# A change to a kernel

A Trainium2 kernel in Tile. Each change is traced through the code before it is run; then its result is given, and at the end why.

## The inputs

The reference program's inputs, by name, type and shape:

~~~text
x: float32 [8, 256, 256]
ctx_1024: float32 [8, 77, 256]
fside_BxS2_0: float32 [8, 77]
mask_BxS2_bk0: bool [8, 77]
g_xattn: float32 [4]
g_ffn: float32 [4]
L0_xattn_Wq: float32 [256, 256]
L0_xattn_bq: float32 [256]
L0_xattn_Wk: float32 [256, 256]
L0_xattn_bk: float32 [256]
L0_xattn_Wv: float32 [256, 256]
L0_xattn_bv: float32 [256]
L0_ffn_gate_w: float32 [8, 256]
L0_ffn_gate_bias: float32 [8]
L0_ffn_w1: float32 [8, 256, 256]
L0_ffn_w3: float32 [8, 256, 256]
L0_ffn_w2: float32 [8, 256, 256]
L0_ffn_sw1: float32 [512, 256]
L0_ffn_sw3: float32 [512, 256]
L0_ffn_sw2: float32 [256, 512]
L1_xattn_Wq: float32 [256, 256]
L1_xattn_Wk: float32 [256, 256]
L1_xattn_Wv: float32 [256, 256]
L1_xattn_Wo: float32 [256, 256]
L1_ffn_centroids: float32 [8, 256]
L1_ffn_ln_g: float32 [8, 256]
L1_ffn_ln_b: float32 [8, 256]
L1_ffn_w1: float32 [8, 256, 1024]
L1_ffn_b1: float32 [8, 1024]
L1_ffn_w2: float32 [8, 1024, 256]
L1_ffn_b2: float32 [8, 256]
L2_xattn_ln_x_g: float32 [256]
L2_xattn_ln_x_b: float32 [256]
L2_xattn_ln_l_g: float32 [256]
L2_xattn_ln_l_b: float32 [256]
L2_xattn_q_gamma: float32 [64]
L2_xattn_k_gamma: float32 [64]
L2_xattn_W_q: float32 [256, 256]
L2_xattn_W_kv: float32 [256, 512]
L2_xattn_W_out: float32 [256, 256]
L2_xattn_b_out: float32 [256]
L2_ffn_Ws1: float32 [256, 128]
L2_ffn_Ws2: float32 [128, 256]
L2_ffn_W1: float32 [8, 256, 128]
L2_ffn_W2: float32 [8, 128, 256]
L2_ffn_Wr: float32 [256, 8]
L3_xattn_Wq: float32 [256, 256]
L3_xattn_bq: float32 [256]
L3_xattn_Wkv: float32 [256, 512]
L3_xattn_bkv: float32 [512]
L3_xattn_Wp: float32 [256, 256]
L3_xattn_bp: float32 [256]
L3_ffn_Wg: float32 [256, 8]
L3_ffn_bg: float32 [8]
L3_ffn_We: float32 [8, 256, 256]
L3_ffn_be: float32 [8, 256]
~~~

## The kernel

This version passes the check below. Parts that the changes do not touch are left out, as marked.

~~~python
from contextlib import ExitStack
import concourse.bass as bass
import concourse.tile as tile
from concourse import mybir
from concourse.bass_types import dram_disjoint_views
from concourse.masks import make_identity
from concourse._compat import with_exitstack
F32 = mybir.dt.float32
AF = mybir.ActivationFunctionType
ALU = mybir.AluOpType
AX = mybir.AxisListType
P = 128
B, S, S2, D = 8, 256, 77, 256
NT = B * S // P
NB = 4
TB = NT // NB
E = 8
EPS = 1e-5
NEG = -3.0e38
CAP = 384
SLOTS = E * CAP
FAR = 16384.0
TILES0 = (2 * B * S - E) // P + E + 1
COLS = {}
# ... lines 25 to 32 left out
NCOLS = _n
ROWS = {}
# ... lines 35 to 41 left out
NROWS = _n
def skewed(works):
    live = []
    works = iter(works)
    more = True
    while more or live:
        new = next(works, None) if more else None
        if new is None:
            more = False
        else:
            live[:0] = new if isinstance(new, list) else [new]
        for w in list(live):
            if next(w, "end") == "end":
                live.remove(w)
def rounds_later(n, work):
    for _ in range(n):
        yield
    yield from work
@with_exitstack
def tile_gated_blocks(ctx: ExitStack, tc: tile.TileContext, a, out):
    nc = tc.nc
    const = ctx.enter_context(tc.tile_pool(name="const", bufs=1))
    wpool = ctx.enter_context(tc.tile_pool(name="w", bufs=2))
    act = ctx.enter_context(tc.tile_pool(name="act", bufs=2))
    small = ctx.enter_context(tc.tile_pool(name="small", bufs=4))
    ps2 = ctx.enter_context(tc.tile_pool(name="ps2", bufs=2, space=bass.MemoryType.PSUM))
    ps1 = ctx.enter_context(tc.tile_pool(name="ps1", bufs=4, space=bass.MemoryType.PSUM))
    def two_banks(name):
        return ps2.tile([P, 2, 512], F32, tag="two", name=name)
    def one_bank(name):
        return ps1.tile([P, 512], F32, tag="one", name=name)
    x = [const.tile([P, D], F32, tag=f"x{t}", name=f"x{t}") for t in range(NT)]
    x_in = a["x"].rearrange("b (s p) d -> (b s) p d", p=P)
    x_out = out.rearrange("b (s p) d -> (b s) p d", p=P)
    rows = const.tile([P, NROWS], F32, tag="rows", name="rows")
    nc.sync.dma_start(out=rows, in_=a["rows"].partition_broadcast(P))
    for t in range(TB):
        nc.sync.dma_start(out=x[t], in_=x_in[t])
    cols = const.tile([P, NCOLS], F32, tag="cols", name="cols")
    nc.sync.dma_start(out=cols, in_=a["cols"])
    ctxT = const.tile([P, 2, B * S2], F32, tag="ctxT", name="ctxT")
    nc.sync.dma_start(out=ctxT, in_=a["ctxT"])
    wexp = wpool.tile([P, 8192], F32, tag="wexp", bufs=1, name="wexp")
    def load_attn_weights(layer):
        w = wpool.tile([P, 2, 1024], F32, tag="wattn", bufs=1, name=f"wattn{layer}")
        src = a[f"wattn{layer}"]
        nc.sync.dma_start(out=w[:, :, : src.shape[2]], in_=src)
        return w
    wattn0 = load_attn_weights(0)
    for t in range(TB, NT):
        nc.sync.dma_start(out=x[t], in_=x_in[t])
    gatew = const.tile([P, 4, 2, E], F32, tag="gatew", name="gatew")
    nc.sync.dma_start(out=gatew, in_=a["gatew"])
    ebias = const.tile([E, D], F32, tag="ebias", name="ebias")
    nc.sync.dma_start(out=ebias, in_=a["ebias"])
    ident = const.tile([P, P], F32, tag="ident", name="ident")
    make_identity(nc, ident)
    eps = const.tile([P, 1], F32, tag="eps", name="eps")
    nc.gpsimd.memset(eps, EPS)
    eps2 = const.tile([P, 1], F32, tag="eps2", name="eps2")
    nc.gpsimd.memset(eps2, EPS * EPS)
    desc = const.tile([P, 1, E], F32, tag="desc", name="desc")
    for e in range(E):
        nc.gpsimd.memset(desc[:, :, e : e + 1], float(E - e))
    head8 = const.tile([P, 8], F32, tag="head8", name="head8")
# ... lines 107 to 115 left out
    head4 = const.tile([P, 4], F32, tag="head4", name="head4")
# ... lines 117 to 119 left out
    ones_f = act.tile([P, P], F32, tag="sq", name="ones_f")
    nc.gpsimd.memset(ones_f, 1.0)
    ones = const.tile([P, P], BF16, tag="ones", name="ones")
# ... lines 123 to 127 left out
    before = const.tile([P, P], BF16, tag="before", name="before")
    nc.gpsimd.tensor_copy(before, ones_f)
    first_place = const.tile([P, 1, E], F32, tag="first_place", name="first_place")
    for e in range(E):
        nc.gpsimd.memset(first_place[:, :, e : e + 1], float(e * CAP))
    numbers = const.tile([P, TILES0, 1], F32, tag="numbers", name="numbers")
    for i in range(TILES0):
        nc.gpsimd.memset(numbers[:, i : i + 1, :], float(i))
    up_to = const.tile([P, E, E], F32, tag="up_to", name="up_to")
# ... lines 137 to 139 left out
    dram = ctx.enter_context(tc.tile_pool(name="dram", bufs=1, space=bass.MemoryType.DRAM))
    sorted_in = dram.tile([SLOTS, D], F32, tag="sorted_in", name="sorted_in")
    sorted_out = dram.tile([SLOTS + 1, D], F32, tag="sorted_out", name="sorted_out")
    scattered = dram_disjoint_views(sorted_in[:, :], NT)
    plain_in = dram.tile([NT * P, D], F32, tag="plain_in", name="plain_in")
    zeros = act.tile([P, 1, D], F32, tag="sq", name="zeros")
    nc.gpsimd.memset(zeros, 0.0)
    sorted0_in = dram.tile([TILES0 * P, D], F32, tag="sorted0_in", name="sorted0_in")
    sorted0_out = dram.tile([TILES0 * P, D], F32, tag="sorted0_out", name="sorted0_out")
    scattered0 = dram_disjoint_views(sorted0_in[:, :], 2 * NT)
    w0up = wexp
    for e in range(0, E, 2):
        nc.sync.dma_start(
            out=w0up[:, e * 1024 : (e + 2) * 1024], in_=a["w0up"][:, e * 1024 : (e + 2) * 1024]
        )
    w0down = act.tile([P, E * 512], F32, tag="h", name="w0down")
    shared0 = [act.tile([P, 1024], F32, tag="vl", name=f"shared0_{i}") for i in range(2)]
    shared0 += [act.tile([P, 512], F32, tag="oT", name=f"shared0_{i}") for i in (2, 3)]
    off = 0
    for w in shared0:
        nc.sync.dma_start(out=w, in_=a["w0s"][:, off : off + w.shape[1]])
        off += w.shape[1]
    nc.sync.dma_start(out=w0down, in_=a["w0down"])
    for rows_, n in ((sorted0_in, TILES0), (sorted_in, SLOTS // P)):
        nc.sync.dma_start(
            out=rows_.rearrange("(n p) d -> p n d", p=P), in_=zeros.to_broadcast([P, n, D])
        )
    nc.sync.dma_start(out=sorted_out[SLOTS : SLOTS + 1, :], in_=zeros[:1, 0, :])
    def col(name, i=0, n=P):
        return cols[:n, COLS[name] + i : COLS[name] + i + 1]
    def row(name, n=P):
        lo, hi = ROWS[name]
        return rows[:n, lo:hi]
    th = const.tile([P, 8], F32, tag="th", name="th")
    nc.scalar.activation(th, row("g"), AF.Tanh)
    def add_scaled(t, y, scale):
        nc.vector.scalar_tensor_tensor(x[t], y, scale, x[t], ALU.mult, ALU.add)
    def moments(src, n, np_=P, name=""):
        mv = small.tile([P, 8, 2], F32, tag="mv", name=f"mv{name}")
        for j in range(n):
            st = small.tile([P, 6], F32, tag="st", name=f"st{name}_{j}")
            nc.vector.bn_stats(st[:np_], src(j))
            nc.vector.bn_aggr(mv[:np_, j, :], st[:np_])
        return mv
    def scales(mv, n, np_=P, times=1, name=""):
        sd = small.tile([P, 8], F32, tag="sd", name=f"sd{name}")
        add, scale = (eps, 1.0) if times == 1 else (eps2, 1.0 + EPS)
        nc.scalar.activation(
            sd[:np_, :n], mv[:np_, :n, 1], AF.Sqrt, bias=add[:np_], scale=scale
        )
        rs = small.tile([P, 8], F32, tag="rs", name=f"rs{name}")
        nc.vector.reciprocal(rs[:np_, :n], sd[:np_, :n])
        return rs
    def normalize(src, dst, n, np_=P, times=1, name=""):
        mv = moments(src, n, np_, name)
        rs = scales(mv, n, np_, times, name)
        for j in range(n):
            nc.vector.tensor_scalar(
                dst(j), src(j), mv[:np_, j, 0:1], rs[:np_, j : j + 1], ALU.subtract, ALU.mult
            )
        return mv, rs
    def norm_block(blk, name, times=1):
        xn = act.tile([P, TB, D], F32, tag="xn", name=f"xn_{name}_{blk}")
        normalize(
            lambda j: x[blk * TB + j], lambda j: xn[:, j, :], TB, P, times, f"{name}_{blk}"
        )
        return xn
    def transposed(src, name):
        pt = two_banks(f"pt_{name}")
        for c in range(2):
            for j in range(TB):
                nc.tensor.transpose(
                    pt[:, c, j * P : (j + 1) * P], src[:, j, c * P : (c + 1) * P], ident
                )
        return pt
    def to_features(xn, name):
        pt = transposed(xn, name)
        xT = act.tile([P, 2, 512], F32, tag="xT", bufs=4, name=f"xT_{name}")
        nc.scalar.copy(xT[:, 0, :], pt[:, 0, :])
        nc.vector.tensor_copy(xT[:, 1, :], pt[:, 1, :])
        return xT
    def context_keys(w, bias, name):
        kT = act.tile([P, 2, B * S2], F32, tag="kT", bufs=1, name=f"kT_{name}")
        half = B * S2 // 2
        for c in range(2):
            pk = two_banks(f"pk_{name}_{c}")
            for n in range(2):
                for dc in range(2):
                    nc.tensor.matmul(
                        pk[:, n, :half],
                        w[:, dc, 256 + c * P : 256 + (c + 1) * P],
                        ctxT[:, dc, n * half : (n + 1) * half],
# ... lines 232 to 235 left out
            if bias is None:
                nc.vector.tensor_copy(dst, pk[:, :, :half])
            else:
                nc.vector.tensor_scalar(dst, pk[:, :, :half], col(bias, c), None, ALU.add)
        return kT
    def context_values(w, bias, heads, name):
        hd = D // heads
        v = act.tile([S2, B, heads, hd + 1], F32, tag="v", bufs=1, name=f"v_{name}")
# ... lines 244 to 262 left out
    def queries(w, xT, finish, name):
        qT = act.tile([P, 2, 512], F32, tag="features", bufs=3, name=f"qT_{name}")
        pq = two_banks(f"pq_{name}")
        for c in range(2):
            for dc in range(2):
                nc.tensor.matmul(
                    pq[:, c, :], w[:, dc, c * P : (c + 1) * P], xT[:, dc, :],
                    start=(dc == 0), stop=(dc == 1),
                )
            finish(qT[:, c, :], pq[:, c, :], c)
        return qT
    def project_out(b, av, w, gate, name):
        oT = act.tile([P, 2, S], F32, tag="oT", name=f"oT_{name}_{b}")
# ... lines 276 to 286 left out
    def attention0():
# ... lines 288 to 291 left out
        def work(b, qT):
            q0 = (b % 2) * 2
            ps = one_bank(f"s_L0_{b}")
            psv = ps[:, : 2 * S2].rearrange("p (j k) -> p j k", k=S2)
            for j in range(2):
                for c in range(2):
                    nc.tensor.matmul(
                        psv[:, j, :],
                        qT[:, c, (q0 + j) * P : (q0 + j + 1) * P],
                        kT[:, c, b * S2 : (b + 1) * S2],
                        start=(c == 0),
                        stop=(c == 1),
                    )
            m = small.tile([P, 16, 1], F32, tag="m", name=f"m_L0_{b}")
            nc.vector.tensor_reduce(m[:, :2, :], psv, AX.X, ALU.max)
            sp = act.tile([P, 16, S2], F32, tag="sp", bufs=3, name=f"sp_L0_{b}")
            nc.vector.tensor_tensor(
                sp[:, :2, :], psv, m[:, :2, :].to_broadcast([P, 2, S2]), ALU.subtract
            )
            yield
            pt = one_bank(f"spt_L0_{b}")
            for j in range(2):
                nc.tensor.transpose(pt[:S2, j * P : (j + 1) * P], sp[:, j, :], ident)
            pT = act.tile([S2, 2 * P], F32, tag="kd", name=f"pT_L0_{b}")
            nc.scalar.activation(pT, pt[:S2, : 2 * P], AF.Exp)
            yield
            for j in range(2):
                t = 2 * b + j
                av = one_bank(f"av_L0_{t}")
                nc.tensor.matmul(
                    av[:, : D + 1], pT[:, j * P : (j + 1) * P], v[:, b, 0, :], start=True, stop=True
                )
                rec = small.tile([P, 1], F32, tag="rec0", name=f"rec_L0_{t}")
                nc.vector.reciprocal(rec, av[:, D : D + 1])
                nc.vector.tensor_scalar(rec, rec, gate, None, ALU.mult)
                add_scaled(t, av[:, :D], rec)
        def works():
            for blk in range(NB):
                xT = to_features(norm_block(blk, "A0"), f"A0_{blk}")
                qT = queries(
                    w, xT,
                    lambda o, i, c: nc.vector.tensor_scalar(o, i, col("L0_bq", c), None, ALU.add),
                    f"L0_{blk}",
                )
                for b in (2 * blk, 2 * blk + 1):
                    yield work(b, qT)
        skewed(works())
    def attention16(layer, w, gate, kbias, vbias, q_finish, key_bias, out_bias, after=None,
                    arrive=None, meanwhile=iter(())):
        L = f"L{layer}"
        qTs = {}
        def block(blk):
            if arrive is not None:
                arrive(blk)
            xn = norm_block(blk, f"A{layer}")
            yield
            if out_bias is not None:
                for t in range(blk * TB, (blk + 1) * TB):
                    nc.gpsimd.tensor_tensor(x[t], x[t], out_bias, ALU.add)
            xT = to_features(xn, f"A{layer}_{blk}")
            yield
            qTs[blk] = queries(w, xT, q_finish, f"{L}_{blk}")
        first = block(0)
        for step in (meanwhile, first, meanwhile, first):
            next(step, None)
        kT = context_keys(w, kbias, L)
        v = act.tile([S2, B, 8, 48], F32, tag="v", bufs=1, name=f"v_{L}")
        nc.gpsimd.memset(v[:, :, :, 16:32], 0.0)
        for b in range(B):
            pv = one_bank(f"pv_{L}_{b}")
            for dc in range(2):
                nc.tensor.matmul(
                    pv[:S2, :D], ctxT[:, dc, b * S2 : (b + 1) * S2], w[:, dc, 512:768],
# ... lines 365 to 377 left out
        def block_keys(b):
            kd = act.tile([P, 2, 4, S2], F32, tag="kd", name=f"kd_{L}_{b}")
            for c in range(2):
                nc.gpsimd.tensor_tensor(
                    kd[:, c],
                    kT[:, c : c + 1, b * S2 : (b + 1) * S2].to_broadcast([P, 4, S2]),
                    head4.unsqueeze(2).to_broadcast([P, 4, S2]),
                    ALU.mult,
                )
            return kd
        def scores(t, qT, kd):
            b, j = t // 2, t % TB
            sp = act.tile([P, 16, S2], F32, tag="sp", bufs=3, name=f"sp_{L}_{t}")
            m = small.tile([P, 16, 1], F32, tag="m", name=f"m_{L}_{t}")
            for c in range(2):
# ... lines 393 to 401 left out
                psv = ps[:, :, : 4 * S2].rearrange("p a (h k) -> p a h k", k=S2)
                spc = sp[:, 8 * c : 8 * c + 8, :]
                spv = spc.rearrange("p (a h) k -> p a h k", a=2)
                mc = m[:, 8 * c : 8 * c + 8, :]
# ... lines 406 to 414 left out
                else:
# ... lines 416 to 421 left out
                    nc.gpsimd.tensor_tensor(spc, spc, mc.to_broadcast([P, 8, S2]), ALU.subtract)
            return sp
        def weights(sp, t):
            z = small.tile([P, 16, 1], F32, tag="m", name=f"z_{L}_{t}")
            for c in range(2):
                spc = sp[:, 8 * c : 8 * c + 8, :]
                zc = z[:, 8 * c : 8 * c + 8, :]
                nc.scalar.activation(spc, spc, AF.Exp)
                nc.vector.tensor_reduce(zc, spc, AX.X, ALU.add)
                nc.vector.reciprocal(zc, zc)
                nc.gpsimd.tensor_tensor(spc, spc, zc.to_broadcast([P, 8, S2]), ALU.mult)
        def turned(sp, pT, t):
            j = t % 2
            for g in range(4):
                pt = one_bank(f"spt_{L}_{t}_{g}")
                for i in range(4):
                    nc.tensor.transpose(pt[:S2, i * P : (i + 1) * P], sp[:, 4 * g + i, :], ident)
                nc.scalar.copy(
                    pT[:, 4 * g : 4 * g + 4, j * P : (j + 1) * P],
                    pt[:S2, :].rearrange("p (h q) -> p h q", q=P),
                )
        pTs = {}
        def work(t, qT, kd):
            b = t // 2
            sp = scores(t, qT, kd)
            yield
            weights(sp, t)
            yield
            if t % 2 == 0:
                pTs[b] = act.tile([S2, 16, S], F32, tag="h", name=f"pT_{L}_{b}")
            turned(sp, pTs[b], t)
            yield
            if t % 2 == 0:
                return
            av = one_bank(f"av_{L}_{b}")
            for c in range(2):
                for i in range(2):
                    for g in range(4):
                        pair = 4 * c + g
                        nc.tensor.matmul(
                            av[32 * g : 32 * g + 32, c * S : (c + 1) * S],
                            v[:, b, pair, 16 * i : 16 * i + 32],
                            pTs[b][:, 2 * pair + i, :],
                            start=(i == 0),
                            stop=(i == 1),
                            tile_position=(0, 32 * g),
                        )
            yield from project_out(b, av, w, gate, L)
        def works():
            next(first, None)
            for blk in range(NB):
                for t in range(blk * TB, (blk + 1) * TB):
                    if t % 2 == 0:
                        kd = block_keys(t // 2)
                    new = [work(t, qTs[blk], kd)]
                    if t % TB == 1 and blk + 1 < NB:
                        new.append(block(blk + 1))
                    if t % TB == 3 and after is not None and blk > 0:
                        new = [rounds_later(1, after(blk - 1))] + new
                    yield new
            if after is not None:
                for _ in range(4):
                    yield iter(())
                yield after(NB - 1)
        skewed(works())
    def rms_scales(ss, np_, n, name):
        nc.scalar.activation(ss[:np_, :n], ss[:np_, :n], AF.Sqrt, scale=1.0 / 64.0)
        nc.vector.tensor_scalar(ss[:np_, :n], ss[:np_, :n], 1e-8, None, ALU.max)
        nc.vector.reciprocal(ss[:np_, :n], ss[:np_, :n])
    def context2():
        w = load_attn_weights(2)
        half = B * S2 // 2
        kept = const.tile([P, B, S2], mybir.dt.uint8, tag="kept", name="kept")
        nc.sync.dma_start(
            out=kept.rearrange("p b k -> p (b k)"), in_=a["mask"].partition_broadcast(P)
        )
        away = const.tile([P, B, S2], F32, tag="away", name="away")
        nc.vector.tensor_scalar(away, kept, 1.0, -NEG, ALU.subtract, ALU.mult)
        bout = const.tile([P, D], F32, tag="bout", name="bout2")
        nc.vector.tensor_scalar(bout, row("L2_bout"), th[:, 2:3], None, ALU.mult)
        cx = act.tile([S2, B, D], F32, tag="h", name="cx")
        nc.sync.dma_start(out=cx, in_=a["ctx"])
        normalize(lambda b: cx[:, b, :], lambda b: cx[:, b, :], B, S2, 1, "cx")
        cxT = act.tile([P, 2, B * S2], F32, tag="kT", bufs=1, name="cxT")
        for c in range(2):
            pt = two_banks(f"pt_cx_{c}")
            for b in range(B):
                nc.tensor.transpose(
                    pt[:, b // 4, (b % 4) * S2 : (b % 4 + 1) * S2],
                    cx[:, b, c * P : (c + 1) * P],
                    ident[:S2, :S2],
                )
            nc.vector.tensor_scalar(
                cxT[:, c, :].rearrange("p (n k) -> p n k", k=half), pt[:, :, :half],
                col("L2_xg", c), col("L2_xb", c), ALU.mult, ALU.add,
            )
        vc = act.tile([S2, B, D], F32, tag="v", bufs=1, name="vc")
        ssc = small.tile([P, 32], F32, tag="ss", name="ssc")
        for b in range(B):
            pk = one_bank(f"pk_cx_{b}")
            for dc in range(2):
                nc.tensor.matmul(
                    pk[:S2, :], cxT[:, dc, b * S2 : (b + 1) * S2], w[:, dc, 256:768],
                    start=(dc == 0), stop=(dc == 1),
                )
            nc.vector.tensor_copy(cx[:, b, :], pk[:S2, :D])
            nc.scalar.copy(vc[:, b, :], pk[:S2, D:])
            sq = act.tile([P, 512], F32, tag="sq", name=f"sq_cx_{b}")
            nc.scalar.activation(sq[:S2, :D], pk[:S2, :D], AF.Square)
            nc.vector.tensor_reduce(
                ssc[:S2, 4 * b : 4 * b + 4], sq[:S2, :D].rearrange("p (h d) -> p h d", d=64),
                AX.X, ALU.add,
            )
        rms_scales(ssc, S2, 32, "cx")
        cxv = cx.rearrange("p b (h d) -> p (b h) d", d=64)
        nc.vector.tensor_tensor(
            cxv, cxv, ssc[:S2, :].unsqueeze(2).to_broadcast([S2, 32, 64]), ALU.mult
        )
        kcT = act.tile([P, 2, B * S2], F32, tag="kT", bufs=1, name="kcT")
        for c in range(2):
            pt = two_banks(f"pt_kc_{c}")
            for b in range(B):
                nc.tensor.transpose(
                    pt[:, b // 4, (b % 4) * S2 : (b % 4 + 1) * S2],
                    cx[:, b, c * P : (c + 1) * P],
                    ident[:S2, :S2],
                )
            nc.vector.tensor_scalar(
                kcT[:, c, :].rearrange("p (n k) -> p n k", k=half), pt[:, :, :half],
                col("L2_kg"), None, ALU.mult,
            )
        return w, kcT, vc, away, bout
    def attention2(w, kcT, vc, away, bout):
        gate = th[:, 2:3]
        chunks = ((0, S2), (S2, P), (S2 + P, P))
        n_keys = S2 + S
        def scores(t, qT, kT):
            b, j = t // 2, t % TB
            sp = act.tile([P, 4, n_keys], F32, tag="sp", bufs=3, name=f"sp_L2_{t}")
            m = small.tile([P, 16, 1], F32, tag="m", name=f"m_L2_{t}")
            z = small.tile([P, 16, 1], F32, tag="m", name=f"z_L2_{t}")
            for c in range(2):
                ps = two_banks(f"s_L2_{t}_{c}")
                for h in range(2):
                    nc.tensor.matmul(
                        ps[:, h, :n_keys],
                        qT[h * 64 : (h + 1) * 64, c, j * P : (j + 1) * P],
                        kT[h * 64 : (h + 1) * 64, c, b % 2, :],
                        start=True, stop=True,
                    )
                nc.vector.tensor_tensor(
                    ps[:, :, :S2], ps[:, :, :S2], away[:, b : b + 1, :].to_broadcast([P, 2, S2]),
                    ALU.add,
                )
                mc = m[:, 2 * c : 2 * c + 2, :]
                nc.vector.tensor_reduce(mc, ps[:, :, :n_keys], AX.X, ALU.max, negate=True)
                for h in range(2):
                    i = 2 * c + h
                    nc.scalar.activation(
                        sp[:, i, :], ps[:, h, :n_keys], AF.Exp, bias=m[:, i, :],
                        accum_out=z[:, i, :],
                    )
            return sp, z
        def weights(sp, z):
            nc.vector.reciprocal(z[:, :4, :], z[:, :4, :])
            for c in range(2):
                nc.gpsimd.tensor_tensor(
                    sp[:, 2 * c : 2 * c + 2, :], sp[:, 2 * c : 2 * c + 2, :],
                    z[:, 2 * c : 2 * c + 2, :].to_broadcast([P, 2, n_keys]), ALU.mult,
                )
        def turned(sp, pT, t):
            j = t % 2
            for ck, (k0, kn) in enumerate(chunks):
                pt = one_bank(f"spt_L2_{t}_{ck}")
                for h in range(4):
                    nc.tensor.transpose(
                        pt[:kn, h * P : (h + 1) * P], sp[:, h, k0 : k0 + kn], ident
                    )
                nc.scalar.copy(
                    pT[:kn, ck, :, j * P : (j + 1) * P],
                    pt[:kn, :].rearrange("p (h q) -> p h q", q=P),
                )
        pTs = {}
        def work(t, qT, kT, vl):
            b = t // 2
            sp, z = scores(t, qT, kT)
            yield
            weights(sp, z)
            yield
            if t % 2 == 0:
                pTs[b] = act.tile([P, 3, 4, S], F32, tag="h", name=f"pT_L2_{b}")
            turned(sp, pTs[b], t)
            yield
            if t % 2 == 0:
                return
            av = one_bank(f"av_L2_{b}")
            for c in range(2):
                for ck, (k0, kn) in enumerate(chunks):
                    for i in range(2):
                        f = slice(c * P + 64 * i, c * P + 64 * i + 64)
                        nc.tensor.matmul(
                            av[64 * i : 64 * i + 64, c * S : (c + 1) * S],
                            vc[:, b, f] if ck == 0 else vl[:, (b % 2) * 2 + ck - 1, f],
                            pTs[b][:kn, ck, 2 * c + i, :],
                            start=(ck == 0),
                            stop=(ck == 2),
                            tile_position=(0, 64 * i),
                        )
            yield from project_out(b, av, w, gate, "L2")
        made = {}
        def block(blk):
            xn = norm_block(blk, "A2", 2)
            yield
            for t in range(blk * TB, (blk + 1) * TB):
                nc.gpsimd.tensor_tensor(x[t], x[t], bout, ALU.add)
            pt = transposed(xn, f"A2_{blk}")
            lnT = act.tile([P, 2, 512], F32, tag="xT", bufs=4, name=f"lnT_{blk}")
# ... lines 639 to 646 left out
            vl = act.tile([P, TB, D], F32, tag="vl", name=f"vl_{blk}")
            ss = small.tile([P, 32], F32, tag="ss", name=f"ss_{blk}")
            for j in range(TB):
# ... lines 650 to 661 left out
                sq = act.tile([P, 512], F32, tag="sq", name=f"sq_{blk}_{j}")
                nc.scalar.activation(sq, pq[:, 0, :], AF.Square)
                nc.scalar.copy(vl[:, j, :], pq[:, 1, :D])
                nc.vector.tensor_reduce(
                    ss[:, 8 * j : 8 * j + 8], sq.rearrange("p (h d) -> p h d", d=64),
# ... lines 667 to 676 left out
            qT = act.tile([P, 2, 512], F32, tag="features", bufs=3, name=f"qT_L2_{blk}")
# ... lines 678 to 680 left out
            for c in range(2):
                nc.gpsimd.tensor_copy(
                    kT[:, c, :, :S2],
                    kcT[:, c, 2 * blk * S2 : (2 * blk + 2) * S2].rearrange(
                        "p (b k) -> p b k", k=S2
                    ),
# ... lines 687 to 693 left out
            for c in range(2):
# ... lines 695 to 697 left out
                )
            made[blk] = (qT, kT, vl)
        def works():
            first, second = block(0), block(1)
            for step in (first, first, second, first, second, first, first, first):
                next(step, None)
            yield second
            for blk in range(NB):
                for t in range(blk * TB, (blk + 1) * TB):
                    new = [work(t, *made[blk])]
                    if t % TB == 2 and blk + 2 < NB:
                        new.append(block(blk + 2))
                    yield new
        skewed(works())
# ... lines 712 to 724 left out
    def rt(name, n=E):
        return small.tile([P, NT, n], F32, tag=f"route{n}", bufs=8 if n == E else 8, name=name)
    def rt16(name):
        return small.tile([P, NT, E], BF16, tag="route16", bufs=1, name=name)
    def over_experts(v):
        return v.to_broadcast([P, NT, E])
    def first_best(s, name):
        best = rt(f"best_{name}", 1)
        nc.vector.tensor_reduce(best, s, AX.X, ALU.max)
        hot = rt(f"hot_{name}")
        nc.vector.tensor_tensor(hot, s, over_experts(best), ALU.is_equal)
        nc.vector.tensor_tensor(hot, hot, desc.to_broadcast([P, NT, E]), ALU.mult)
        place = rt(f"place_{name}", 1)
        nc.vector.tensor_reduce(place, hot, AX.X, ALU.max)
        nc.vector.tensor_tensor(hot, hot, over_experts(place), ALU.is_equal)
        return best, hot
    def two_best(s, name):
        best1, hot1 = first_best(s, f"{name}_1")
        rest = rt(f"rest_{name}")
        nc.vector.scalar_tensor_tensor(rest, hot1, NEG, s, ALU.mult, ALU.add)
        best2, hot2 = first_best(rest, f"{name}_2")
        return best1, hot1, best2, hot2
    def softmax8(s, name):
        m = rt(f"sm_m_{name}", 1)
        nc.vector.tensor_reduce(m, s, AX.X, ALU.max)
        p = rt(f"sm_{name}")
        nc.vector.tensor_tensor(p, s, over_experts(m), ALU.subtract)
        nc.scalar.activation(p, p, AF.Exp)
        z = rt(f"sm_z_{name}", 1)
        nc.vector.tensor_reduce(z, p, AX.X, ALU.add)
        nc.vector.reciprocal(z, z)
        nc.vector.tensor_tensor(p, p, over_experts(z), ALU.mult)
        return p
    def gates_tile(layer):
        return const.tile([P, NT, E], F32, tag=f"gates{layer}", name=f"gates{layer}")
    def add_expert_bias(gates, name):
        for blk in range(NB):
# ... lines 762 to 766 left out
            gT = act.tile([E, 512], F32, tag="features", bufs=3, name=f"gT_{name}_{blk}")
# ... lines 768 to 775 left out
    def expert_weights(src, n, half=0):
        first = wexp[:, half * 4096 : half * 4096 + 2048]
        nc.sync.dma_start(out=first[:, :n], in_=src[:, :n])
        rest = wexp[:, half * 4096 + 2048 : half * 4096 + 4096]
        nc.sync.dma_start(out=rest[:, : src.shape[1] - n], in_=src[:, n:])
        return first, rest
    def down(blk, hT, nf, w2, gate, name):
        for j in range(TB):
            t = blk * TB + j
            py = one_bank(f"py_{name}_{t}")
            for f in range(nf):
                nc.tensor.matmul(
                    py[:, :D], hT[:, f, j * P : (j + 1) * P], w2[:, f, :],
                    start=(f == 0), stop=(f == nf - 1),
                )
            add_scaled(t, py[:, :D], gate(t))
    def experts0():
        tg = th[:, 4:5]
        xns, xTs = [], []
        for blk in range(NB):
            tag, bufs = ("xn", 2) if blk < 2 else ("sp", 3)
            xn = act.tile([P, TB, D], F32, tag=tag, bufs=bufs, name=f"xn_F0_{blk}")
            normalize(
                lambda j: x[blk * TB + j], lambda j: xn[:, j, :], TB, P, 1, f"F0_{blk}"
            )
            xns.append(xn)
            xTs.append(to_features(xn, f"F0_{blk}"))
        logits = routing_logits(0, xTs)
        rows1 = const.tile([P, NT, 1], I32, tag="rows1", name="rows1")
        rows2 = const.tile([P, NT, 1], I32, tag="rows2", name="rows2")
        gate1 = const.tile([P, NT, 1], F32, tag="gate01", name="gate01")
        gate2 = const.tile([P, NT, 1], F32, tag="gate02", name="gate02")
        owner = const.tile([1, 2, TILES0], I32, tag="owner", name="owner")
        def route():
# ... lines 810 to 817 left out
            seen = small.tile([P, NT + 1, E], BF16, tag="seen0", bufs=1, name="seen0")
# ... lines 819 to 837 left out
            part = small.tile([P, E, 1], F32, tag="part0", bufs=1, name="part0")
# ... lines 839 to 847 left out
            tiles = small.tile([P, E, 1], F32, tag="tiles0", bufs=1, name="tiles0")
            nc.vector.tensor_reduce(tiles, more, AX.X, ALU.add)
            sums = small.tile([P, E, E], F32, tag="sums0", bufs=1, name="sums0")
# ... lines 851 to 853 left out
            end = small.tile([P, E, 1], F32, tag="end0", bufs=1, name="end0")
# ... lines 855 to 868 left out
            over = act.tile([1, TILES0, E], F32, tag="sq", name="over0")
# ... lines 870 to 873 left out
            whose = small.tile([1, TILES0, 1], F32, tag="whose0", bufs=1, name="whose0")
# ... lines 875 to 889 left out
        hTs = act.tile([P, 2, 4, 512], F32, tag="h", name="hT_shared0")
# ... lines 891 to 913 left out
        def pair(k):
            rows_ = slice(2 * k * P, (2 * k + 2) * P)
            xs = act.tile([P, 2, D], F32, tag="sp", bufs=3, name=f"xs_F0_{k}")
            nc.sync.dma_start(
                out=xs, in_=sorted0_in[rows_, :].rearrange("(j p) d -> p j d", p=P)
            )
# ... lines 920 to 935 left out
            xT = act.tile([P, 2, 2, P], F32, tag="features", bufs=3, name=f"xT_F0_{k}")
# ... lines 937 to 948 left out
            h = act.tile([P, 2, D], F32, tag="kd", name=f"h_F0_{k}")
# ... lines 950 to 959 left out
            hT = act.tile([P, 2, 2, P], F32, tag="xT", bufs=4, name=f"hT_F0_{k}")
# ... lines 961 to 972 left out
            ys = act.tile([P, 2, D], F32, tag="xn", name=f"ys_F0_{k}")
            nc.scalar.copy(ys.rearrange("p j d -> p (j d)"), py)
            nc.sync.dma_start(
                out=sorted0_out[rows_, :].rearrange("(j p) d -> p j d", p=P), in_=ys
            )
# ... lines 978 to 981 left out
        def works():
            yield pair(0)
            next(shares[2], None)
            for k in range(1, TILES0 // 2):
                yield pair(k)
# ... lines 987 to 989 left out
        def gather(blk):
            for t in range(blk * TB, (blk + 1) * TB):
                for i, (rows_, _) in enumerate(sources):
                    nc.gpsimd.indirect_dma_start(
                        out=back[:, t, i, :], out_offset=None, in_=sorted0_out,
                        in_offset=bass.IndirectOffsetOnAxis(ap=rows_[:, t, :], axis=0),
                    )
        def arrive(blk):
            for t in range(blk * TB, (blk + 1) * TB):
                for i, (_, gate) in enumerate(sources):
                    add_scaled(t, back[:, t, i, :], gate[:, t, :])
            if 0 < blk < NB - 1:
                gather(blk + 1)
        def rest():
            gather(0)
            gather(1)
            next(shares[3])
            yield
            next(shares[3], None)
        return arrive, rest()
    def experts1():
        tg = th[:, 5:6]
        def rb(name, n=E, dtype=F32):
            return small.tile([P, TB, n], dtype, tag=f"rb{n}_{dtype}", bufs=6, name=name)
        gate = const.tile([P, NT, 1], F32, tag="gate1", name="gate1")
        place = const.tile([P, NT, 1], I32, tag="place1", name="place1")
        source = const.tile([P, NT, 1], I32, tag="source1", name="source1")
        hots = const.tile([P, NT, E], F32, tag="gates1", name="hots1")
        seen = const.tile([P, NT + 1, E], BF16, tag="seen1", name="seen1")
        nc.gpsimd.memset(seen[:, 0:1, :], 0.0)
        def route(blk):
            t0, t1 = blk * TB, (blk + 1) * TB
            xf = act.tile([P, TB, D], F32, tag="xn", name=f"xf_{blk}")
# ... lines 1023 to 1073 left out
            nc.vector.tensor_tensor(at, at, first_place.to_broadcast([P, TB, E]), ALU.add)
            nc.vector.tensor_tensor(at, at, hot, ALU.mult)
            own = rb(f"own_{blk}", 1)
            nc.vector.tensor_reduce(own, at, AX.X, ALU.add)
            nc.vector.tensor_copy(place[:, t0:t1, :], own)
            nc.vector.tensor_scalar(source[:, t0:t1, :], own, float(SLOTS), None, ALU.min)
            nc.vector.tensor_scalar(own, own, float(SLOTS), None, ALU.is_ge)
            nc.vector.tensor_tensor(own, own, gate[:, t0:t1, :], ALU.mult)
            nc.vector.tensor_tensor(hot, hot, own.to_broadcast([P, TB, E]), ALU.mult)
            for j in range(TB):
                nc.vector.tensor_scalar(
                    xf[:, j, :], xf[:, j, :], again[:, j : j + 1], None, ALU.mult
                )
                nc.gpsimd.indirect_dma_start(
                    out=scattered[t0 + j], in_=xf[:, j, :],
                    out_offset=bass.IndirectOffsetOnAxis(ap=place[:, t0 + j, :], axis=0),
                    in_offset=None,
                    bounds_check=SLOTS - 1, oob_is_err=False,
                )
            nc.sync.dma_start(
                out=plain_in[t0 * P : t1 * P, :].rearrange("(j p) d -> p j d", p=P), in_=xf
            )
        return route, lambda: sorted_experts1(gate, source, hots, seen)
    def sorted_experts1(gate, source, hots, seen):
        b2 = [act.tile([P, 4, D], F32, tag="vl", name=f"b2rows{i}") for i in range(2)]
        for i in range(2):
            nc.sync.dma_start(
                out=b2[i].rearrange("p e d -> p (e d)"),
                in_=a["b2"][i * 4 * D : (i + 1) * 4 * D].partition_broadcast(P),
            )
        pc = one_bank("pc_1")
        nc.tensor.matmul(pc[:, :E], ones, seen[:, NT, :], start=True, stop=True)
        most = small.tile([P, 1], F32, tag="most", name="most")
        nc.vector.tensor_reduce(most, pc[:, :E], AX.X, ALU.max)
        beyond = const.tile([P, 1], I32, tag="beyond", name="beyond")
        nc.vector.tensor_scalar(beyond, most, float(CAP), None, ALU.is_gt)
        weights = {}
        def load(e, part, half=None):
            at = 2 * (e % 2 if half is None else half) + part
            to = wexp[:, at * 2048 : (at + 1) * 2048]
            nc.sync.dma_start(out=to, in_=a["w1"][e][:, part * 2048 : (part + 1) * 2048])
            weights[e, part] = to
            return to
        def up(e, w1, xl, n, name):
            hT = act.tile([P, 8, 512], F32, tag="h", name=f"hT_{name}")
            for f in range(8):
                if f % 2 == 0:
                    pu = two_banks(f"pu_{name}_{f}")
                for dc in range(2):
# ... lines 1123 to 1130 left out
        def scaled(e, pt, n, name):
            xl = act.tile([P, 2, 512], F32, tag="features", bufs=3, name=f"xl_{name}")
            for c in range(2):
                nc.vector.tensor_scalar(
                    xl[:, c, :n], pt[:, c, :n],
                    col("L1_ln_g", 2 * e + c), col("L1_ln_b", 2 * e + c), ALU.mult, ALU.add,
                )
            return xl
        def leftovers():
            for blk in range(NB):
                xs = act.tile([P, TB, D], F32, tag="xn", name=f"xs_all_{blk}")
                nc.sync.dma_start(
                    out=xs,
                    in_=plain_in[blk * TB * P : (blk + 1) * TB * P, :].rearrange(
                        "(j p) d -> p j d", p=P
                    ),
                )
                xT = to_features(xs, f"all_{blk}")
                for e in range(E):
                    name = f"all_{e}_{blk}"
                    for part in range(2):
                        load(e, part, 1)
                    hT = up(
                        e, weights[e, 0].rearrange("p (c f) -> p c f", c=2),
                        scaled(e, xT, 512, name), 512, name,
                    )
                    w2 = weights[e, 1].rearrange("p (f d) -> p f d", d=D)
                    for j in range(TB):
                        t = blk * TB + j
                        py = one_bank(f"py_{name}_{t}")
                        for f in range(8):
                            nc.tensor.matmul(
                                py[:, :D], hT[:, f, j * P : (j + 1) * P], w2[:, f, :],
                                start=(f == 0), stop=(f == 7),
                            )
                        y = act.tile([P, D], F32, tag="sq", name=f"y_{name}_{t}")
                        nc.vector.tensor_tensor(y, py[:, :D], b2[e // 4][:, e % 4, :], ALU.add)
                        add_scaled(t, y, hots[:, t, e : e + 1])
        first = [load(0, part) for part in range(2)]
        context = context2()
        flag = nc.values_load(beyond[0:1, 0:1], min_val=0, max_val=1)
        with tc.If(flag > 0):
            leftovers()
        weights[0, 0], weights[0, 1] = first
        for part in range(2):
            load(1, part)
        nt = CAP // P
        def work(e):
            name = f"F1_{e}"
            xs = act.tile([P, nt, D], F32, tag="xT", bufs=4, name=f"xs_{name}")
            nc.sync.dma_start(
                out=xs,
                in_=sorted_in[e * CAP : (e + 1) * CAP, :].rearrange("(j p) d -> p j d", p=P),
            )
            pt = two_banks(f"pt_{name}")
            for c in range(2):
                for j in range(nt):
                    nc.tensor.transpose(
                        pt[:, c, j * P : (j + 1) * P], xs[:, j, c * P : (c + 1) * P], ident
                    )
            xl = scaled(e, pt, CAP, name)
            yield
            hT = up(e, weights[e, 0].rearrange("p (c f) -> p c f", c=2), xl, CAP, name)
            if e + 2 < E:
                load(e + 2, 0)
            yield
            w2 = weights[e, 1].rearrange("p (f d) -> p f d", d=D)
            ys = act.tile([P, nt, D], F32, tag="xn", name=f"ys_{name}")
            for j in range(nt):
                py = one_bank(f"py_{name}_{j}")
                for f in range(8):
                    nc.tensor.matmul(
                        py[:, :D], hT[:, f, j * P : (j + 1) * P], w2[:, f, :],
                        start=(f == 0), stop=(f == 7),
                    )
                nc.vector.tensor_tensor(ys[:, j, :], py[:, :D], b2[e // 4][:, e % 4, :], ALU.add)
            if e + 2 < E:
                load(e + 2, 1)
            nc.sync.dma_start(
                out=sorted_out[e * CAP : (e + 1) * CAP, :].rearrange("(j p) d -> p j d", p=P),
                in_=ys,
            )
        skewed(work(e) for e in range(E))
        for t in range(NT):
            if t % TB == 0:
                yts = act.tile([P, TB, D], F32, tag="xT", bufs=4, name=f"yts_{t // TB}")
            yt = yts[:, t % TB, :]
            nc.gpsimd.indirect_dma_start(
                out=yt, out_offset=None, in_=sorted_out,
                in_offset=bass.IndirectOffsetOnAxis(ap=source[:, t, :], axis=0),
            )
            add_scaled(t, yt, gate[:, t, :])
        return context
    def experts2():
        tg = th[:, 6:7]
        shared = act.tile([P, 512], F32, tag="kd", name="w2_shared")
        nc.sync.dma_start(out=shared, in_=a["w2s"])
        def split(up, down):
            return (
                up.rearrange("p (c f) -> p c f", c=2), down.rearrange("p (f d) -> p f d", d=D)
            )
        xTs = [to_features(norm_block(blk, "F2"), f"F2_{blk}") for blk in range(NB)]
        logits = rt("logits2")
        nc.vector.tensor_copy(logits, routing_logits(2, xTs))
        best1, hot1, best2, hot2 = two_best(logits, "F2")
        ratio = rt("ratio2", 1)
        nc.vector.tensor_tensor(ratio, best2, best1, ALU.subtract)
        nc.scalar.activation(ratio, ratio, AF.Exp)
        p1 = rt("p1_2", 1)
        nc.vector.tensor_scalar(p1, ratio, 1.0, None, ALU.add)
        nc.vector.reciprocal(p1, p1)
        nc.vector.tensor_tensor(ratio, ratio, p1, ALU.mult)
        nc.vector.tensor_tensor(hot1, hot1, over_experts(p1), ALU.mult)
        nc.vector.tensor_tensor(hot2, hot2, over_experts(ratio), ALU.mult)
        nc.vector.tensor_tensor(hot1, hot1, hot2, ALU.add)
        nc.vector.tensor_scalar(hot1, hot1, 1.0, None, ALU.is_ge)
        gates = gates_tile(2)
        nc.vector.tensor_scalar(gates, hot1, tg, None, ALU.mult)
        ones1 = small.tile([P, 1], F32, tag="ones1", name="ones1")
        nc.gpsimd.memset(ones1, 1.0)
        count = small.tile([P, 1], F32, tag="count", name="count")
# ... lines 1252 to 1254 left out
        some = small.tile([P, 1], mybir.dt.int32, tag="some", name="some")
        nc.vector.tensor_scalar(some[:1], pc[:1, :1], 0.0, None, ALU.is_gt)
        def work(blk, experts, name, w1, w2, gate):
            hT = act.tile([P, 8, 512], F32, tag="h", name=f"hT_{name}")
            for i, e in enumerate(experts):
                if i % 2 == 0:
                    pu = two_banks(f"pu_{name}_{i}")
                for dc in range(2):
                    nc.tensor.matmul(
                        pu[:, i % 2, :], w1[:, dc, e * P : (e + 1) * P], xTs[blk][:, dc, :],
                        start=(dc == 0), stop=(dc == 1),
                    )
                r = act.tile([P, 512], F32, tag="sq", name=f"r_{name}_{i}")
                nc.vector.tensor_scalar(r, pu[:, i % 2, :], 0.0, None, ALU.max)
                nc.scalar.activation(hT[:, i, :], r, AF.Square)
            yield
            for i, e in enumerate(experts):
                down(
                    blk, hT[:, i : i + 1, :], 1, w2[:, e : e + 1, :],
                    lambda t: gate(t, e), f"{name}_{i}",
                )
# ... lines 1276 to 1288 left out
    def experts3():
# ... lines 1290 to 1298 left out
        _, hot1, _, hot2 = two_best(p, "F3")
# ... lines 1300 to 1305 left out
        nc.vector.tensor_scalar(z, z, tg, None, ALU.mult)
        nc.vector.tensor_tensor(gates, gates, over_experts(z), ALU.mult)
        add_expert_bias(gates, "F3")
        for t in range(NT):
            for e in range(0, E, 2):
                py = one_bank(f"py_F3_{t}_{e}")
                for dc in range(2):
                    nc.tensor.matmul(
                        py,
                        xTs[t // TB][:, dc, (t % TB) * P : (t % TB + 1) * P],
                        wv[dc][:, e * D : (e + 2) * D],
                        start=(dc == 0),
                        stop=(dc == 1),
                    )
                for i in range(2):
                    add_scaled(t, py[:, i * D : (i + 1) * D], gates[:, t, e + i : e + i + 1])
            nc.sync.dma_start(out=x_out[t], in_=x[t])
    attention0()
    wattn1 = load_attn_weights(1)
    arrive, meanwhile = experts0()
    route1, run1 = experts1()
    attention16(
        1, wattn1, th[:, 1:2], None, None,
        lambda o, i, c: nc.scalar.mul(o, i, 0.25), "fside", None, route1,
        arrive, meanwhile,
    )
    attention2(*run1())
    wattn3 = load_attn_weights(3)
    experts2()
    bp = const.tile([P, D], F32, tag="bout", name="bout3")
    nc.vector.tensor_scalar(bp, row("L3_bp"), th[:, 3:4], None, ALU.mult)
    attention16(
        3, wattn3, th[:, 3:4], "L3_bk", "L3_bv",
        lambda o, i, c: nc.vector.tensor_scalar(o, i, col("L3_bq", c), 0.25, ALU.add, ALU.mult),
        None, bp,
    )
    experts3()
def _layout(i):
    import numpy as np
    def split(w):
        return w.reshape(-1, P, w.shape[-1]).transpose(1, 0, 2)
    def flat(*ws):
        return np.concatenate([split(w).reshape(P, -1) for w in ws], axis=1)
    def features(v):
        return v.reshape(-1, P).T
    def twice(v):
        return np.concatenate([v, v]).reshape(P, 1)
    a = {}
    a["x"] = i["x"]
    ctx = i["ctx_1024"]
    a["ctx"] = ctx.transpose(1, 0, 2)
# ... lines 1357 to 1391 left out
    a["w1"] = np.stack([flat(i["L1_ffn_w1"][e], i["L1_ffn_w2"][e]) for e in range(E)])
    a["b2"] = i["L1_ffn_b2"].reshape(-1)
    a["w2"] = flat(
        np.concatenate(list(i["L2_ffn_W1"]), axis=1), np.concatenate(list(i["L2_ffn_W2"]), axis=0)
# ... lines 1396 to 1426 left out
def kernel(**inputs):
# ... lines 1428 to 1434 left out
    args = {
        n: nc.dram_tensor(
# ... lines 1437 to 1440 left out
    out = nc.dram_tensor("out_0_dram", (B, S, D), F32, kind="ExternalOutput").ap()
# ... lines 1442 to 1446 left out
~~~

## The check

Each version is built for the chip and then run in the instruction-level simulator with its race detector on. The run must end, and the outputs must be finite and agree with the reference within bounds. A version can fail by a data race, a semaphore race, a deadlock, NaN or inf, wrong values, a read of memory that it has not written, or a refusal by the build. The simulator fills memory that was never written with NaN and refuses most reads of bytes that still belong to an earlier tile. Tile gives a tile its slot at its first write; tiles of one tag take their slots in the order in which the code first writes them, while other ready work may be reordered; a deadlock over slots is found when the kernel is built. The race detector takes semaphore waits and drains, with what follows from them, as order. Queue order serves between TensorE's matmuls and transposes, except in the row-tile case below; on another engine it does not order a compute instruction's write after an earlier compute instruction's read, whatever the distance. It also counts as data races, when nothing orders them, two engines on one PSUM bank and 32-partition quadrant, reads included; two matmuls from different row tiles of one tiling mode into one bank and quadrant; and two Pool instructions in which different Q7 cores both read or both write the same 16 partitions, the cores being counted from each operand's start partition. A wait on an engine's compute instruction covers its earlier compute instructions. Most reads of SBUF or PSUM bytes last written under another tensor's name are refused, padding included.

## Change 1, to the kernel above

~~~diff
--- before.py
+++ after.py
@@ -337,7 +337,7 @@
                     yield work(b, qT)
         skewed(works())
     def attention16(layer, w, gate, kbias, vbias, q_finish, key_bias, out_bias, after=None,
-                    arrive=None, meanwhile=iter(())):
+                    arrive=None, meanwhile=iter(()), beside=iter(())):
         L = f"L{layer}"
         qTs = {}
         def block(blk):
@@ -480,7 +480,8 @@
                         new = [rounds_later(1, after(blk - 1))] + new
                     yield new
             if after is not None:
-                for _ in range(4):
+                yield beside
+                for _ in range(3):
                     yield iter(())
                 yield after(NB - 1)
         skewed(works())
@@ -489,7 +490,8 @@
         nc.vector.tensor_scalar(ss[:np_, :n], ss[:np_, :n], 1e-8, None, ALU.max)
         nc.vector.reciprocal(ss[:np_, :n], ss[:np_, :n])
     def context2():
-        w = load_attn_weights(2)
+        w = act.tile([P, 2, 512], F32, tag="vl", name="wkv2")
+        nc.sync.dma_start(out=w, in_=a["wattn2"][:, :, 256:768])
         half = B * S2 // 2
         kept = const.tile([P, B, S2], mybir.dt.uint8, tag="kept", name="kept")
         nc.sync.dma_start(
@@ -502,6 +504,7 @@
         cx = act.tile([S2, B, D], F32, tag="h", name="cx")
         nc.sync.dma_start(out=cx, in_=a["ctx"])
         normalize(lambda b: cx[:, b, :], lambda b: cx[:, b, :], B, S2, 1, "cx")
+        yield
         cxT = act.tile([P, 2, B * S2], F32, tag="kT", bufs=1, name="cxT")
         for c in range(2):
             pt = two_banks(f"pt_cx_{c}")
@@ -515,13 +518,15 @@
                 cxT[:, c, :].rearrange("p (n k) -> p n k", k=half), pt[:, :, :half],
                 col("L2_xg", c), col("L2_xb", c), ALU.mult, ALU.add,
             )
+        yield
+        yield
         vc = act.tile([S2, B, D], F32, tag="v", bufs=1, name="vc")
         ssc = small.tile([P, 32], F32, tag="ss", name="ssc")
         for b in range(B):
             pk = one_bank(f"pk_cx_{b}")
             for dc in range(2):
                 nc.tensor.matmul(
-                    pk[:S2, :], cxT[:, dc, b * S2 : (b + 1) * S2], w[:, dc, 256:768],
+                    pk[:S2, :], cxT[:, dc, b * S2 : (b + 1) * S2], w[:, dc, :],
                     start=(dc == 0), stop=(dc == 1),
                 )
             nc.vector.tensor_copy(cx[:, b, :], pk[:S2, :D])
@@ -532,6 +537,8 @@
                 ssc[:S2, 4 * b : 4 * b + 4], sq[:S2, :D].rearrange("p (h d) -> p h d", d=64),
                 AX.X, ALU.add,
             )
+            if b % 2 == 1:
+                yield
         rms_scales(ssc, S2, 32, "cx")
         cxv = cx.rearrange("p b (h d) -> p (b h) d", d=64)
         nc.vector.tensor_tensor(
@@ -550,8 +557,10 @@
                 kcT[:, c, :].rearrange("p (n k) -> p n k", k=half), pt[:, :, :half],
                 col("L2_kg"), None, ALU.mult,
             )
-        return w, kcT, vc, away, bout
-    def attention2(w, kcT, vc, away, bout):
+        of_context2.append((kcT, vc, away, bout))
+    of_context2 = []
+    def attention2(w):
+        kcT, vc, away, bout = of_context2[0]
         gate = th[:, 2:3]
         chunks = ((0, S2), (S2, P), (S2 + P, P))
         n_keys = S2 + S
@@ -1095,7 +1104,9 @@
             )
         return route, lambda: sorted_experts1(gate, source, hots, seen)
     def sorted_experts1(gate, source, hots, seen):
-        b2 = [act.tile([P, 4, D], F32, tag="vl", name=f"b2rows{i}") for i in range(2)]
+        b2 = [
+            act.tile([P, 4, D], F32, tag="sp", bufs=3, name=f"b2rows{i}") for i in range(2)
+        ]
         for i in range(2):
             nc.sync.dma_start(
                 out=b2[i].rearrange("p e d -> p (e d)"),
@@ -1167,7 +1178,6 @@
                         nc.vector.tensor_tensor(y, py[:, :D], b2[e // 4][:, e % 4, :], ALU.add)
                         add_scaled(t, y, hots[:, t, e : e + 1])
         first = [load(0, part) for part in range(2)]
-        context = context2()
         flag = nc.values_load(beyond[0:1, 0:1], min_val=0, max_val=1)
         with tc.If(flag > 0):
             leftovers()
@@ -1220,7 +1230,6 @@
                 in_offset=bass.IndirectOffsetOnAxis(ap=source[:, t, :], axis=0),
             )
             add_scaled(t, yt, gate[:, t, :])
-        return context
     def experts2():
         tg = th[:, 6:7]
         shared = act.tile([P, 512], F32, tag="kd", name="w2_shared")
@@ -1327,9 +1336,10 @@
     attention16(
         1, wattn1, th[:, 1:2], None, None,
         lambda o, i, c: nc.scalar.mul(o, i, 0.25), "fside", None, route1,
-        arrive, meanwhile,
+        arrive, meanwhile, context2(),
     )
-    attention2(*run1())
+    run1()
+    attention2(load_attn_weights(2))
     wattn3 = load_attn_weights(3)
     experts2()
     bp = const.tile([P, D], F32, tag="bout", name="bout3")
~~~

### Trace

**Step 1. The hunks.**
- `attention16` gains `beside=iter(())`, used only where `after is not None`.
- The tail of `works()` yields `beside`, then three empty rounds instead of four, then `after(NB - 1)`.
- `context2` becomes a generator. `w` moves from tag `wattn` to `wkv2`, tag `vl` ([P,2,512] F32, 4096 bytes), loaded from columns 256:768.
- Yields are added after the `cx` normalize (tag `h`), twice after `cxT` (tag `kT`), and after each odd `b` in the `vc` loop (tags `v`, `sq`, PSUM `one`).
- The key/value matmul reads `w[:, dc, :]`.
- The results go to `of_context2`, and `attention2(w)` unpacks entry 0.
- `b2rows` moves from tag `vl` to tag `sp` with bufs 3.
- The `context2()` call and the return leave `sorted_experts1`.
- The call site passes `context2()`, then runs `run1()` and `attention2(load_attn_weights(2))`.

**Step 2. The weights.** Is `wkv2` the same data? `a["wattn2"][:, :, 256:768]` is 512 columns, and the old matmul used `w[:, dc, 256:768]`, so `w[:, dc, :]` matches. Its slot is one of two `vl` slots, last held by `shared0[0]` and `shared0[1]` (1024 floats each, 4096 bytes). The readers of those belong to the `shares`, whose lines are partly left out. `rest()` steps `shares[3]` from `meanwhile` before the keys of layer 1, so the printed calls finish before `beside` starts. Nothing printed contradicts the slot being free.

**Step 3. The results and `b2rows`.** `of_context2 = []` is bound before any `next` runs the generator body, and `skewed` runs until `live` is empty, so the append happens before `attention2` reads entry 0. `b2rows` is 4·256·4 = 4096 bytes. An `sp` slot is at least 16·77·4 = 4928 bytes, so it fits. Two of three slots are held while the printed lines of `sorted_experts1` ask for no other `sp` tile.

**Step 4. Rounds of `skewed`.** Let R0 be the round where `works()` yields t = 15. One `yield new` per t puts t = 14 at R-1, t = 13 at R-2, t = 12 at R-3 and t = 11 at R-4. `beside` enters at R1. `work` is fully printed: scores, yield, weights, yield, turned, yield, then for odd t the `av` matmuls. So:
- t = 11: turned R-2, `av_L1_5` R-1.
- t = 12: turned R-1, first write of `pT_L1_6`.
- t = 13: turned R0, `av_L1_6` R1.
- t = 14: turned R1, first write of `pT_L1_7`.
- t = 15: turned R2, `av_L1_7` R3.

`beside` runs its first part (`cx`) in R1, `cxT` in R2, nothing in R3, and begins `vc` in R4.

**Step 5. `kT` and `v`, one slot each.** Can `cxT` get `kT`'s slot? The readers of `kT_L1` are `block_keys(b)`, the last being b = 7, called at t = 14 in R-1, before R2. Can `vc` get the slot of `v_L1`? Its last reader is the `av_L1_7` loop in R3, and `vc` is first written in R4. The double yield places it behind that reader, so this order is sound by itself.

**Step 6. Tag `h`, two slots.** `h` has no `bufs` argument, so it takes the pool's 2. Up to R0 it alternates: `pT_L1_5` and `pT_L1_6` hold the two slots. In R1 the list is walked newest first, since `live[:0] = ...` inserts at the front: `beside`, the delayed `after(2)`, work(15), work(14), work(13). So the code writes, in R1:
1. `nc.sync.dma_start(out=cx, in_=a["ctx"])`, the first write of `cx`;
2. turned(14), the first write of `pT_L1_7`;
3. `av_L1_6`, the last reads of `pT_L1_6`.

`cx` takes the slot of `pT_L1_5`, whose last reader `av_L1_5` was written in R-1. That slot frees without trouble. `cx` then keeps it until the `pt_kc` transposes in the last part of `context2`, several rounds later.

`pT_L1_7` is the next tile of the tag. Its only possible slot is that of `pT_L1_6`, which is released only after the `av_L1_6` matmuls. They stand later in the code. Is that merely a wait that reordering can satisfy?

**Step 7. What `av_L1_6` needs.** It needs a PSUM slot: `av = one_bank(f"av_{L}_{b}")`, tag `one`, 4 slots. Just before it in the code, turned(14) runs g = 0..3:
- `pt = one_bank(f"spt_{L}_{t}_{g}")`, written by four transposes;
- `nc.scalar.copy(pT[:, 4 * g : 4 * g + 4, ...], pt...)`, its only reader.

By hand: g = 0 takes a bank, transposes, and its copy is the first write of `pT_L1_7`, so it waits for the `h` slot. g = 1, 2 and 3 take the other banks, and their copies write the same slotless tile. All four `one` slots are now held. `av_L1_6` is the fifth tile of the tag counted from `spt_L1_14_0`, and tiles of one tag are first written in code order, so it can start only once one of the four `spt_L1_14` tiles is released.

The cycle is:
- `av_L1_6` waits for the release of one of the four `spt_L1_14` tiles;
- each of those releases waits for that tile's scalar copy into `pT_L1_7`;
- the copies wait for a slot of `h`, held by `pT_L1_6` and `cx`;
- `pT_L1_6` is released only after `av_L1_6`.

**Step 8. Could `cx` leave first?** `cx` is overwritten from `pk` in the `vc` loop and read by `pt_kc`. The loop writes `vc`, whose slot belongs to `v_L1` until `av_L1_7`, which reads `pT_L1_7`. So `cx` cannot leave before `pT_L1_7` exists. Its `pk_cx` banks also come later in tag `one`. Both ways out are closed.

**Step 9. Was the cycle there before?** Formerly `cx` was written in `sorted_experts1`, after `attention16` ended. `pT_L1_7` then took the slot of `pT_L1_5`, already released, so the copies drained the `one` banks and `av_L1_6` proceeded. The added tile in `h` makes the difference. Layer 3 passes no `after` and is unaffected.

**Step 10. Do unseen lines matter?** Parts of `route`, `scores` and `project_out` are left out. Other `one` tiles from them could only add holders ahead of or behind these; none removes a tile between `spt_L1_14_0` and `av_L1_6`. `work` and `turned` are printed in full, and `turned(14)` directly precedes the final part of work(13) in the walk.

**Step 11. Weighing.** The weight slice, `b2rows`, `kT` and `v` orders hold up on the printed lines. The slot cycle between `h` and `one` in R1 follows from code order alone and holds on every schedule. It should be met while the kernel is built, before any value is computed. The forecast is a deadlock over slots.

Verdict before the run: it deadlocks (chance of passing: 4 in 100).

### Result

The version deadlocked.

~~~text
DeadlockException: Deadlock detected!
Tile bout3_9506 (needed by I-9507, InstTensorScalarPtr from kernel.py::1346) is waiting for a slot of tag 'bout' of pool 'const' (bufs=1); all of that tag's slots are held by bout2_3555.
Tile wattn2_7393 (needed by I-7394, InstDMACopy from kernel.py::88) is waiting for a slot of tag 'wattn' of pool 'w' (bufs=1); all of that tag's slots are held by wattn1_660.
Tile pT_L1_7_3649 (needed by I-3655, InstTensorCopy from kernel.py::439) is waiting for a slot of tag 'h' of pool 'act' (bufs=2); all of that tag's slots are held by cx_3557, pT_L1_6_3410.
Tile av_L1_6_3674 (needed by I-3675, InstMatmult from kernel.py::461) is waiting for a slot of tag 'one' of pool 'ps1' (bufs=4); all of that tag's slots are held by spt_L1_14_0_3650, spt_L1_14_1_3656, spt_L1_14_2_3662, spt_L1_14_3_3668.
If the tiles on a line above must be live at the same time, raise bufs= for their tag or give some of them another tag.
  line 1452, in kernel: with _tile.TileContext(nc) as tc:
~~~

## Trying a fix

Steps 6 and 7 found this fault: `cx_3557` and `pT_L1_6_3410` hold tag `h`, while the four `spt_L1_14` tiles hold tag `one` against `av_L1_6_3674`. The repair must place the first write of `cx` after that of `pT_L1_7_3649`, so `beside` enters one round later.

~~~diff
--- before.py
+++ after.py
@@ -481,6 +481,7 @@
                     yield new
             if after is not None:
+                yield iter(())
                 yield beside
-                for _ in range(3):
+                for _ in range(2):
                     yield iter(())
                 yield after(NB - 1)
~~~

In R1 `pT_L1_7` takes the slot that `av_L1_5` freed, so the copies drain the `one` banks and `av_L1_6` runs. `cx`, now in R2, waits only for `av_L1_6`. `cxT` moves to R3 and `vc` to R5, behind `av_L1_7`. `after(NB - 1)` stays in R5. The remaining risk is a later slot or PSUM conflict with the partly printed `route` and `project_out`, or a fault the deadlock hid; a pass is likely. Chance of passing: 88 in 100.

The patched version passed the check.

The pass confirms the forecast: no conflict with the partly printed `route` and `project_out` showed in the check, and the patched version was not run on a chip. Moving `beside` cures the fault and keeps the change; `beside` only enters one round later. "The repair must place" is too strong: another tag for `cx` would also break the cycle, if space allows. Nor is a later entry of `beside` the only way to delay that write: a `yield` before `cx = act.tile` would do so too.

## Why change 1 failed

The deciding rule: tiles of one tag are first written in code order, and a slot passes on only after the last use of the tile that holds it. Before the change `cx` was written only in `run1()`, after the layer 1 attention, so every `pT_L1` tile already had its turn at tag `h`.

On a chip. The build stops while the instructions are being ordered, so no program exists and nothing reaches a chip.

The trace in hindsight. The forecast was right. Steps 6 and 7 decided it, and they hold; the message names the same holders. Step 4's rounds also hold when recounted. Step 10's doubt about left-out lines is settled for this cycle, since no unseen tile appears among the holders of `h` or `one`. Step 2 rested partly on left-out `shares` lines; the patched version keeps that `wkv2` load and passes, which supports it.

To carry over. When a long-lived tile is moved into an interleaved schedule, list the first writes of its tag in the round where it enters, and check that no later tile of that tag waits for a release standing behind other tiles, in PSUM or SBUF, whose own release waits for that later tile.
